# A change to a kernel

A Trainium2 kernel in Tile for eight cores. Each change is traced through the code before it is run; then its result is given, and at the end why.

## The inputs

From the reference program:

~~~python
kernel_name = 'mk_xattn_ffn_d1_seqx_r4_beda4d'
~~~

The reference program's inputs, by name, type and shape, before any split over the cores:

~~~text
x: bfloat16 [4, 512, 512]
ctx_1024: bfloat16 [4, 512, 256]
fside_BxSx2_0: bfloat16 [4, 512, 2]
L0_xattn_Wq: bfloat16 [512, 512]
L0_xattn_Wkv: bfloat16 [256, 1024]
L0_xattn_Wout: bfloat16 [512, 512]
L0_xattn_bout: bfloat16 [512]
L0_ffn_w1: bfloat16 [2048, 512]
L0_ffn_w2: bfloat16 [512, 2048]
L0_ffn_gamma: bfloat16 [512]
~~~

## The kernel

This version passes the check below.

~~~python
from contextlib import ExitStack
import ml_dtypes
import numpy as np
import concourse.bass as bass
import concourse.tile as tile
from concourse import mybir
from concourse.libnrt import PhysicalAddress, get_dma_mask_from_physical
F32 = mybir.dt.float32
F16 = mybir.dt.float16
BF = mybir.dt.bfloat16
ALU = mybir.AluOpType
ACT = mybir.ActivationFunctionType
AX = mybir.AxisListType
ENG = mybir.EngineType
MAGIC = 12582912.0
LIMIT = 240.0 * 240.0
GROUPS = [list(range(8))]
def input_shard_spec():
    b = ("core_a", "core_b")
    e = ("core_a", "core_b", "hbm")
    return {
        "x": (b, "hbm", None),
        "ctx_1024": (b, None, None),
        "fside_BxSx2_0": (b, None, None),
        "L0_ffn_w1": (e, None),
        "L0_ffn_w2": (None, e),
    }
def _consts():
    row = np.arange(128)
    bf = ml_dtypes.bfloat16
    f32c = np.zeros((128, 64), np.float32)
    f32c[:, 0:8] = np.tile(10000.0 ** (-np.arange(4) / 4.0) / (2 * np.pi), 2)[None, :]
    f32c[:, 8:12] = (row // 16 % 4)[:, None] == np.arange(4)[None, :]
    f32c[:, 12:20] = (row // 16)[:, None] == np.arange(8)[None, :]
    f32c[:, 24:56] = (row // 16)[:, None] == (np.arange(32) % 8)[None, :]
    f32c[:, 20] = 1e-11
    f32c[:, 21] = np.log(1e-5 / 127.0)
    sel = np.zeros((16, 2, 128), np.float32)
    d = row % 16
    sel[8 + d // 2, 0, row] = 1.0
    sel[d // 2, 1, row] = np.where(d % 2 == 0, -1.0, 1.0)
    both = np.concatenate([f32c, np.eye(128).astype(bf).view(np.float32)], axis=1)
    return both, sel.reshape(16, 256).astype(bf)
def kernel(tc, ins, outs):
    nc = tc.nc
    x, ctx, pos = ins["x"], ins["ctx_1024"], ins["fside_BxSx2_0"]
    Wq, Wkv, Wout = ins["L0_xattn_Wq"], ins["L0_xattn_Wkv"], ins["L0_xattn_Wout"]
    bout, w1, w2, gamma = ins["L0_xattn_bout"], ins["L0_ffn_w1"], ins["L0_ffn_w2"], ins["L0_ffn_gamma"]
    out = outs[0]
    f32c, selc = _consts()
    seld = nc.inline_tensor(selc, name="selc")
    f32d = nc.inline_tensor(f32c, name="f32c")
    V, P, S, T = nc.vector, nc.gpsimd, nc.scalar, nc.tensor
    with (
        tc.tile_pool(name="sb", bufs=1) as sb,
        tc.tile_pool(name="wk", bufs=2) as wk,
        tc.psum_pool(name="psq", bufs=2) as psq,
        tc.psum_pool(name="psu", bufs=1) as psu,
        tc.psum_pool(name="psm", bufs=1) as psm,
        ExitStack() as order_,
    ):
        every = {ENG.Activation, ENG.Pool, ENG.SP, ENG.DVE, ENG.PE}
        order_.enter_context(tc.manual_schedule(engines=every))
        def sbt(shape, dt, name):
            return sb.tile(shape, dt, name=name)
        once = {}
        def sb1(shape, dt, name):
            if name not in once:
                once[name] = sbt(shape, dt, name)
            return once[name]
        M = psm.tile([128, 512], F32, name="M")
        MK = [psm.tile([128, 512], F32, name=f"MK{i}") for i in range(2)]
        Ub = psu.tile([128, 512], F32, name="Ub")
        def mh(i, dt, n):
            return M[:, 256 * i : 256 * i + 256].bitcast(dt)[:, 0:n]
        ident16 = sbt([128, 128], F16, "ident16")
        both = sbt([128, 128], F32, "both")
        cst, ident = both[:, 0:64], both[:, 64:128].bitcast(BF)
        sel = sbt([16, 256], BF, "sel")
        pos6 = sbt([128, 6, 2], BF, "pos6")
        xt = sbt([128, 2, 512], BF, "xt")
        ct = sbt([128, 4, 256], BF, "ct")
        wq = [sbt([128, 4, 256], BF, f"wq{i}") for i in range(2)]
        wk_ = [sbt([128, 2, 256], BF, f"wk_{i}") for i in range(2)]
        wv = sbt([128, 2, 512], BF, "wv")
        wo = sbt([128, 4, 512], BF, "wo")
        w1s = sbt([128, 2, 512], BF, "w1s")
        w2s = sbt([128, 4, 256], BF, "w2s")
        gam = sbt([128, 512], BF, "gam")
        bob = sbt([128, 512], BF, "bob")
        xb = sbt([128, 2, 512], BF, "xb")
        wkvv = Wkv.rearrange("(c p) f -> p c f", p=128)
        wqv = Wq.rearrange("(c p) f -> p c f", p=128)
        S.dma_start(out=pos6[:, 0:4, :], in_=pos[0].rearrange("(p t) c -> p t c", t=4))
        pid = S.partition_id()
        S.dma_start(out=pos6[:, 4:6, :], in_=pos[0, bass.ds((pid % 2) * 256, 256), :].rearrange("(p t) c -> p t c", t=2))
        D = nc.sync.dma_start
        D(out=xt[:], in_=x[0].rearrange("(p t) f -> p t f", t=2))
        D(out=both[:], in_=f32d[:, :])
        D(out=ct[:], in_=ctx[0].rearrange("(p t) f -> p t f", t=4))
        D(out=sel[:], in_=seld[:, :])
        D(out=wk_[0][:], in_=wkvv[:, :, 0:256])
        D(out=wq[0][:], in_=wqv[:, :, 0:256])
        D(out=wv[:], in_=wkvv[:, :, 512:1024])
        D(out=wk_[1][:], in_=wkvv[:, :, 256:512])
        D(out=wq[1][:], in_=wqv[:, :, 256:512])
        D(out=w1s[:], in_=w1.rearrange("(c p) f -> p c f", p=128))
        D(out=w2s[:], in_=w2.rearrange("(c p) f -> p c f", p=128))
        D(out=wo[:], in_=Wout.rearrange("(c p) f -> p c f", p=128))
        D(out=bob[:], in_=bout[:].partition_broadcast(128))
        D(out=gam[:], in_=gamma[:].partition_broadcast(128))
        one = sbt([128, 1], F32, "one")
        blk = sbt([128, 8], BF, "blk")
        junk = sbt([128, 512], BF, "junk")
        vaug = sbt([128, 4, 32, 18], BF, "vaug")
        onesf = sbt([128, 128], F32, "onesf")
        maskb = sbt([128, 4, 128], BF, "maskb")
        warm = sbt([128, 512], BF, "warm")
        V.memset(warm[:], 0.0)
        V.memset(one[:], 0.0)
        V.memset(vaug[:, :, :, 16], 1.0)
        V.memset(onesf[:], 1.0)
        S.activation(junk[:, 0:1], one[:], ACT.Sin)
        for _ in range(7):
            T.matmul(Ub[:], lhsT=warm[:, 0:128], rhs=warm[:], start=True, stop=True)
        st = sbt([128, 2, 6], F32, "st")
        mv = sbt([128, 2, 2], F32, "mv")
        I32 = mybir.dt.int32
        def rsqrt_steps(y, hv, var, eps, half=0.5):
            tmp = sb1([128, 2], F32, "rsqrt")[:, 0 : y.free_size()]
            yield V.tensor_scalar(hv, var, eps, half, ALU.add, ALU.mult)
            yield V.tensor_scalar(y.bitcast(I32), hv.bitcast(I32), -0.5, float(0x5F3759DF - 2**22), ALU.mult, ALU.add)
            for _ in range(2):
                yield V.tensor_tensor(tmp, y, y, ALU.mult)
                yield V.tensor_tensor(tmp, tmp, hv, ALU.mult)
                yield V.scalar_tensor_tensor(y, tmp, 1.5, y, ALU.subtract, ALU.mult)
        def rsqrt(*a):
            for _ in rsqrt_steps(*a):
                pass
        hv = sbt([128, 2], F32, "hv")
        ys = sbt([128, 2], F32, "ys")
        xc = sbt([128, 2, 512], BF, "xc")
        turns = sbt([128, 6, 2, 8], F32, "turns")
        rnd = sbt([128, 6, 2, 8], F32, "rnd")
        tab = sbt([128, 6, 16], BF, "tab")
        def angles(lo, hi):
            n = hi - lo
            P.tensor_tensor(turns[:, lo:hi, 0, :].rearrange("p t (c j) -> p t c j", c=2), pos6[:, lo:hi, :].unsqueeze(3).to_broadcast([128, n, 2, 4]),
                            cst[:, 0:8].rearrange("p (c j) -> p c j", c=2).unsqueeze(1).to_broadcast([128, n, 2, 4]), ALU.mult)
            P.tensor_scalar(turns[:, lo:hi, 1, :], turns[:, lo:hi, 0, :], 0.25, None, ALU.add)
            tf, rf = (a[:, lo:hi].rearrange("p t s d -> p (t s d)") for a in (turns, rnd))
            P.tensor_scalar(rf, tf, MAGIC, MAGIC, ALU.add, ALU.subtract)
            P.tensor_tensor(rf, tf, rf, ALU.subtract)
        def sine(lo, hi):
            S.activation(tab[:, lo:hi].rearrange("p t d -> p (t d)"), rnd[:, lo:hi].rearrange("p t s d -> p (t s d)"), ACT.Sin, scale=2 * np.pi)
        def center(t):
            V.tensor_scalar(xc[:, t, :], xt[:, t, :], mv[:, t, 0:1], None, ALU.subtract)
        for t in range(2):
            V.bn_stats(st[:, t, :], xt[:, t, :])
        for t in range(2):
            V.bn_aggr(mv[:, t, :], st[:, t, :])
        angles(0, 4)
        angles(4, 6)
        rstd = rsqrt_steps(ys[:], hv[:], mv[:, :, 1], 1e-5)
        wks = [sbt([128, 2, 128], BF, "wks0")]
        wqs = [sbt([128, 4, 128], BF, "wqs0")]
        def swap(dst, src, g0, g1):
            a, b = 128 * (g0 % 2), 128 * (g0 % 2) + 128 * (g1 - g0)
            for i in range(2):
                P.tensor_copy(dst[g0 // 2][:, :, a + i : b : 2], src[g0 // 2][:, :, a + 1 - i : b : 2])
        kTa = sbt([128, 4, 512], BF, "kTa")
        qTa = sbt([128, 4, 256], BF, "qTa")
        qma = sbt([128, 16, 256], BF, "qma")
        kT = [kTa[:, g, :] for g in range(4)]
        qT = [qTa[:, g, :] for g in range(4)]
        qm = [qma[:, 4 * g : 4 * g + 4, :] for g in range(4)]
        def mul(nm, g, p, tb, s, n):
            hold[nm, g, s] = wk.tile([128, n], BF, name=f"m{nm}{s}")
            V.tensor_tensor(hold[nm, g, s][:], p, tb[:, s, :], ALU.mult)
        def kp(g, s, c0=0, c1=2):
            w = (wk_, wks)[s][g // 2]
            for c in range(c0, c1):
                T.matmul(MK[s][:], lhsT=w[:, c, 128 * (g % 2) : 128 * (g % 2) + 128], rhs=cT[:, c, :], start=c == 0, stop=c == 1)
        def km(g, s):
            mul("k", g, MK[s][:], tabk, s, 512)
        def ka(g):
            V.tensor_tensor(kT[g], hold["k", g, 0][:], hold["k", g, 1][:], ALU.add)
        def qp(g, s):
            w = (wq, wqs)[s][g // 2]
            for c in range(4):
                T.matmul(M[:, 256 * s : 256 * s + 256], lhsT=w[:, c, 128 * (g % 2) : 128 * (g % 2) + 128], rhs=xT[:, c, :], start=c == 0, stop=c == 3)
        def qm_(g, s):
            mul("q", g, M[:, 256 * s : 256 * s + 256], tabq, s, 256)
        def qa(g):
            V.tensor_tensor(qT[g], hold["q", g, 0][:], hold["q", g, 1][:], ALU.add)
        def mask(g, t, h0=0, h1=4, E=V):
            E.tensor_tensor(qm[g][:, h0:h1, 128 * t : 128 * t + 128],
                            qT[g][:, 128 * t : 128 * t + 128].unsqueeze(1).to_broadcast([128, h1 - h0, 128]), maskb[:, h0:h1, :], ALU.mult)
        hold, vps = {}, {}
        pairs = [i ^ 1 for i in range(32)]
        def kpc(g, i):
            c, o = i % 2, 256 * (i // 2)
            T.matmul(MK[0][:, o : o + 256], lhsT=wk_[g // 2][:, c, 128 * (g % 2) : 128 * (g % 2) + 128], rhs=cT[:, c, o : o + 256], start=c == 0, stop=c == 1)
        def qpc(g, c0, c1):
            for c in range(c0, c1):
                T.matmul(M[:, 0:256], lhsT=wq[g // 2][:, c, 128 * (g % 2) : 128 * (g % 2) + 128], rhs=xT[:, c, :], start=c == 0, stop=c == 3)
        def kmul(g, s):
            mul("k", g, MK[0][:], tabk, s, 512)
        def qmul(g, s):
            mul("q", g, M[:, 0:256], tabq, s, 256)
        def shuf(nm, g, n):
            hold[nm, g, 2] = wk.tile([128, n], BF, name=f"m{nm}2")
            V.stream_shuffle(hold[nm, g, 2][:].bitcast(I32), hold[nm, g, 1][:].bitcast(I32), pairs)
        def sub(nm, g, dst):
            V.tensor_tensor(dst[g], hold[nm, g, 0][:], hold[nm, g, 2][:], ALU.subtract)
        def vp(t, a):
            for c in range(2):
                T.matmul(a, lhsT=cT[:, c, 128 * t : 128 * t + 128], rhs=wv[:, c, :], start=c == 0, stop=c == 1)
            vps[t] = a
        def vev(t, E):
            E(vaug[:, t, :, 0:16], vps[t].rearrange("p (h d) -> p h d", d=16))
        Lt, Pt, U = {}, {}, {}
        order = [(0, 0), (1, 0), (0, 1), (1, 1), (0, 2), (0, 3), (1, 2), (1, 3)]
        steps = [(t, g, kt) for t, g in order for kt in range(4)]
        def qk(s):
            t, g, kt = steps[s]
            L = psq.tile([128, 2, 512], F32, name="L")
            for i in range(2):
                r = slice(64 * i, 64 * i + 64)
                T.matmul(L[:, i, :], lhsT=kTa[r, g, 128 * kt : 128 * kt + 128], rhs=qma[r, 4 * g : 4 * g + 4, 128 * t : 128 * t + 128],
                         start=True, stop=True)
            Lt[s] = L
        def ex(s):
            p = wk.tile([128, 8, 128], BF, name="Pt", bufs=3)
            S.activation(p[:].rearrange("p h q -> p (h q)"), Lt[s][:].rearrange("p a b -> p (a b)"), ACT.Exp, scale=0.25)
            Pt[s] = p
        def av(s):
            t, g, kt = steps[s]
            if kt == 0:
                U[t, g] = (MK[1], Ub)[s // 4 % 2][:, 0:136].rearrange("p (h d) -> p h d", d=17)
            for h in range(8):
                T.matmul(U[t, g][:, h, :], lhsT=Pt[s][:, h, :], rhs=vaug[:, kt, 8 * g + h, 0:17],
                         start=(kt == 0 and h == 0), stop=kt == 3, skip_group_check=True)
        an = sbt([128, 2, 512], BF, "an")
        aT = sbt([128, 4, 256], BF, "aT")
        def norm(t, g):
            u = U[t, g]
            rc = wk.tile([128, 8], F32, name="rc")
            V.reciprocal(rc[:], u[:, :, 16])
            V.tensor_tensor(an[:, t, 128 * g : 128 * g + 128].rearrange("p (h d) -> p h d", d=16), u[:, :, 0:16],
                            rc[:].unsqueeze(2).to_broadcast([128, 8, 16]), ALU.mult)
        def atr(t, g0, g1):
            bank = {(0, 2): MK[1], (0, 3): Ub, (1, 3): Ub}.get((t, g0))
            if bank is not None:
                pt = bank[:, 136 : 136 + 64 * (g1 - g0)].bitcast(BF).rearrange("p (g q) -> p g q", q=128)
            else:
                pt = mh(1, BF, 128 * (g1 - g0)).rearrange("p (g q) -> p g q", q=128)
            for g in range(g0, g1):
                T.transpose(pt[:, g - g0, :], an[:, t, 128 * g : 128 * g + 128], ident[:])
            hold["a", t, g0] = pt
        def aev(t, g0, g1):
            V.tensor_copy(aT[:, g0:g1, 128 * t : 128 * t + 128], hold["a", t, g0])
        sqk = sbt([128, 4, 512], BF, "sqk")
        sqq = sbt([128, 4, 256], BF, "sqq")
        flag = sbt([1, 1], mybir.dt.int32, "flag")
        def sq(g):
            P.tensor_tensor(sqk[:, g, :], kT[g], kT[g], ALU.mult)
            P.tensor_tensor(sqq[:, g, :], qT[g], qT[g], ALU.mult)
        mx = sbt([128, 2], BF, "mx")
        mxa = sbt([128, 2, 2], BF, "mxa")
        mx2 = sbt([1, 2], F32, "mx2")
        def bsq(g):
            bank = (Ub, MK[1])[g // 2]
            for t in range(6):
                src = sqk[:, g, 128 * t : 128 * t + 128] if t < 4 else sqq[:, g, 128 * (t - 4) : 128 * (t - 3)]
                o = 272 + 16 * t + 8 * (g % 2)
                T.matmul(bank[:, o : o + 8], lhsT=src, rhs=blk[:], start=True, stop=True)
        def bmax(i):
            bank = (Ub, MK[1])[i]
            V.tensor_reduce(mxa[:, 0, i : i + 1], bank[:, 272:336], AX.X, ALU.max)
            V.tensor_reduce(mxa[:, 1, i : i + 1], bank[:, 336:368], AX.X, ALU.max)
            if i == 1:
                V.tensor_tensor(mx[:], mxa[:, :, 0], mxa[:, :, 1], ALU.max)
        def bound(i):
            if i == 2:
                pt = mh(1, BF, 256)
                for j in range(2):
                    T.transpose(pt[0:1, 128 * j : 128 * j + 128], mx[:, j : j + 1], ident[:])
            else:
                V.tensor_reduce(mx2[:], mh(1, BF, 256)[0:1, :].rearrange("p (j q) -> p j q", j=2), AX.X, ALU.max)
                V.tensor_scalar(flag[:], mx2[:, 0:1], mx2[:, 1:2], LIMIT, ALU.mult, ALU.is_le)
        def with_max():
            fq = wk.tile([128, 256], BF, name="fq")
            fm = wk.tile([128, 1], F32, name="fm")
            fk = wk.tile([128, 512], BF, name="fk")
            fv = wk.tile([128, 4, 16], BF, name="fv")
            with tc.For_i(0, 32, 1) as h:
                V.tensor_copy(fm[:], cst[:, bass.ds(h + 24, 1)])
                V.tensor_scalar(fq[:], qTa[:, bass.ds(h // 8, 1), :].rearrange("p o q -> p (o q)"), fm[:], None, ALU.mult)
                V.tensor_copy(fk[:], kTa[:, bass.ds(h // 8, 1), :].rearrange("p o k -> p (o k)"))
                V.tensor_copy(fv[:], vaug[:, :, bass.ds(h, 1), 0:16].rearrange("p k o d -> p k (o d)"))
                for t in range(2):
                    l = MK[0]
                    T.matmul(l[:], lhsT=fq[:, 128 * t : 128 * t + 128], rhs=fk[:], start=True, stop=True)
                    nm = wk.tile([128, 1], F32, name="fnm")
                    sm = wk.tile([128, 1], F32, name="fsm")
                    rs = wk.tile([128, 1], F32, name="frs")
                    V.tensor_reduce(nm[:], l[:], AX.X, ALU.max)
                    V.tensor_scalar(nm[:], nm[:], -0.25, None, ALU.mult)
                    p = wk.tile([128, 512], BF, name="fp")
                    pT = wk.tile([128, 512], BF, name="fpT")
                    S.activation(p[:], l[:], ACT.Exp, bias=nm[:], scale=0.25, accum_out=sm[:])
                    pt = MK[1][:].bitcast(BF)[:, 0:512]
                    for k in range(4):
                        T.transpose(pt[:, 128 * k : 128 * k + 128], p[:, 128 * k : 128 * k + 128], ident[:])
                    V.tensor_copy(pT[:], pt)
                    u = M[:, 0:16]
                    for k in range(4):
                        T.matmul(u, lhsT=pT[:, 128 * k : 128 * k + 128], rhs=fv[:, k, :], start=k == 0, stop=k == 3)
                    V.reciprocal(rs[:], sm[:])
                    V.tensor_scalar(an[:, t, bass.ds(h * 16, 16)], u, rs[:], None, ALU.mult)
        W = {}
        ab = sbt([128, 2], F32, "ab")
        I16 = mybir.dt.int16
        wab = sbt([128, 2, 1024], BF, "wab")
        ones2 = sbt([128, 1], BF, "ones2")
        def wabs(i):
            w = (w1s if i == 0 else w2s)[:].rearrange("p a b -> p (a b)")
            V.tensor_scalar(wab[:, i, :].bitcast(I16), w.bitcast(I16), 0x7FFF, None, ALU.bitwise_and)
        def wsum(i):
            for j in range(8):
                T.matmul(M[:, 480 + i : 481 + i], lhsT=wab[:, i, 128 * j : 128 * j + 128], rhs=ones2[:], start=j == 0, stop=j == 7)
        def wkeep():
            V.tensor_copy(ab[:], M[:, 480:482])
        def wgather():
            aball = sbt([128, 8, 2], F32, "aball")
            with tc.collective(replica_groups=GROUPS, shared_outs=[aball[:]], sems=1) as cc:
                (recv,) = cc.sems
                inc = cc.remote_dma_broadcast_einops(aball[:], ab[:], remote_sem=recv, repeat="R p f -> S p R f")
                cc.wait_inc(recv, inc, acquire=[aball[:]])
            W["aball"] = aball
        mean = sbt([128, 2], F32, "mean")
        mean127 = sbt([128, 2], F32, "mean127")
        sc = sbt([128, 2], F32, "sc")
        lim = sbt([128, 2, 2], F32, "lim")
        part = sbt([128, 2], F32, "part")
        def wpart():
            V.tensor_reduce(part[:], W["aball"][:].rearrange("p r f -> p f r"), AX.X, ALU.add)
        def wtot():
            T.matmul(MK[1][:, 480:482], lhsT=onesf[:], rhs=part[:], start=True, stop=True)
        def wscale():
            V.tensor_scalar(mean[:], MK[1][:, 480:482], 1.0 / (2048 * 512), 1e-5, ALU.mult, ALU.max)
            V.reciprocal(sc[:], mean[:])
            for j, f in enumerate((1.25, -1.25)):
                V.tensor_scalar(lim[:, j, :], mean[:], f, None, ALU.mult)
            V.tensor_scalar(mean127[:], mean[:], 1.0 / 127.0, None, ALU.mult)
        def wclip(i):
            w = (w1s if i == 0 else w2s)[:].rearrange("p a b -> p (a b)")
            W["c", i] = wk.tile([128, 1024], BF, name="wc")
            V.tensor_scalar(W["c", i][:], w, lim[:, 0, i : i + 1], lim[:, 1, i : i + 1], ALU.min, ALU.max)
        def wround(i):
            W["r", i] = wk.tile([128, 1024], F16, name="wr")
            V.tensor_scalar(W["r", i][:], W["c", i][:], sc[:, i : i + 1], 1536.0, ALU.mult, ALU.add)
            W["t", i] = sbt([128, 1024], BF, f"wt{i}")
        def wtr(i, h, k):
            pt = M[:, 0:256].bitcast(F16)
            r = W["r", i]
            for j in (2 * k, 2 * k + 1):
                if i == 0:
                    c, o = 2 * h + j // 2, j % 2
                    src = r[:, 512 * o + 128 * c : 512 * o + 128 * c + 128]
                else:
                    src = r[:, 256 * j + 128 * h : 256 * j + 128 * h + 128]
                T.transpose(pt[:, 128 * j : 128 * j + 128], src, ident16[:])
        def wev(i, h):
            pt = M[:, 0:256].bitcast(F16)
            V.tensor_scalar(W["t", i][:, 512 * h : 512 * h + 512], pt, 1536.0, None, ALU.subtract)
        def wsend(i):
            ev = sbt([128, 8, 1024], BF, f"wt{i}all")
            with tc.collective(replica_groups=GROUPS, shared_outs=[ev[:]], sems=1) as cc:
                (recv,) = cc.sems
                inc = cc.remote_dma_broadcast_einops(ev[:], W["t", i][:], remote_sem=recv, repeat="R p f -> S p R f")
                cc.wait_inc(recv, inc, acquire=[ev[:]])
            W["all", i] = ev
        y2 = [sbt([128, 512], BF, f"y2{t}") for t in range(2)]
        F = {}
        def wouta(t):
            a = MK[t][:]
            T.matmul(a[:], lhsT=ident[:], rhs=xb[:, t, :], start=True, stop=True)
            F["y1p", t] = a
        def woutb(t, g, lo=0, hi=512):
            T.matmul(F["y1p", t][:, lo:hi], lhsT=aT[:, g, 128 * t : 128 * t + 128], rhs=wo[:, g, lo:hi], start=False, stop=g == 3, skip_group_check=True)
        def ln2a(t):
            a = F["y1p", t]
            F["y1", t] = sb1([128, 512], F32, f"y1_{t}")
            s6 = sb1([128, 6], F32, f"s6{t}")
            m2 = sb1([128, 2], F32, f"m2v{t}")
            lv = sb1([128, 1], F32, f"lv{t}")
            sinv = sb1([128, 1], F32, f"sinv{t}")
            V.bn_stats(s6[:], a[:])
            V.bn_aggr(m2[:], s6[:])
            F["ln", t] = m2, lv, sinv
        def ln2l(t):
            m2, lv, sinv = F["ln", t]
            S.activation(lv[:], m2[:, 1:2], ACT.Ln, bias=cst[:, 20:21], scale=1.0 + 1e-6)
        def ln2s(t):
            m2, lv, sinv = F["ln", t]
            S.activation(sinv[:], lv[:], ACT.Exp, scale=-0.5)
            if t == 0:
                return
            es = sb1([128, 1], F32, f"es{t}")
            S.activation(es[:], lv[:], ACT.Exp, scale=0.5, bias=cst[:, 21:22])
            F["es", t] = es
        def ln2g(t):
            a, m2 = F["y1p", t], F["ln", t][0]
            gz = sb1([128, 512], F32, f"gz{t}")
            am = sb1([128, 1], F32, f"am{t}")
            V.scalar_tensor_tensor(gz[:], a[:], m2[:, 0:1], gam[:], ALU.subtract, ALU.mult)
            V.tensor_reduce(am[:], gz[:], AX.X, ALU.max, apply_absolute_value=True)
            F["gz", t] = gz, am
        def ln2r(t):
            (gz, am), sinv = F["gz", t], F["ln", t][2]
            A = sb1([128, 1], F32, f"A{t}")
            rA = sb1([128, 1], F32, f"rA{t}")
            dq = sb1([128, 1], F32, f"dq{t}")
            V.tensor_scalar(A[:], am[:], sinv[:], 1e-5, ALU.mult, ALU.max)
            V.reciprocal(rA[:], A[:])
            V.scalar_tensor_tensor(rA[:], rA[:], 127.0, sinv[:], ALU.mult, ALU.mult)
            F["A", t] = A, rA, dq
        def ln2q(t):
            gz, (A, rA, dq) = F["gz", t][0], F["A", t]
            zq = sb1([128, 512], F16, f"zq{t}")
            V.tensor_scalar(zq[:], gz[:], rA[:], 1536.0, ALU.mult, ALU.add)
            F["zq", t], F["dq", t] = zq, dq
        def ln2d(t):
            V.tensor_scalar(F["dq", t][:], F["A", t][0][:], mean127[:, 0:1], None, ALU.mult)
        def ln2f(t):
            (gz, am), sinv = F["gz", t], F["ln", t][2]
            A = sb1([128, 1], F32, f"A{t}")
            rA = sb1([128, 1], F32, f"rA{t}")
            dq = sb1([128, 1], F32, f"dq{t}")
            zq = sb1([128, 512], F16, f"zq{t}")
            V.tensor_scalar(A[:], am[:], 1.0 / 127.0, F["es", t][:], ALU.mult, ALU.max)
            V.reciprocal(rA[:], A[:])
            for h in range(2):
                V.tensor_scalar(zq[:, 256 * h : 256 * h + 256], gz[:, 256 * h : 256 * h + 256], rA[:], 1536.0, ALU.mult, ALU.add)
            V.tensor_scalar(dq[:], A[:], sinv[:], mean[:, 0:1], ALU.mult, ALU.mult)
            F["zq", t], F["dq", t] = zq, dq
        def ztr2(t):
            for h, bank in enumerate((M, Ub)):
                zp = bank[:, 256:384].bitcast(F16).rearrange("p (c q) -> p c q", c=2)
                for c in range(2):
                    T.transpose(zp[:, c, :], F["zq", t][:, 128 * (2 * h + c) : 128 * (2 * h + c) + 128], ident16[:])
                F["zp", t, h] = zp
        def y1keep(t):
            S.copy(F["y1", t][:], F["y1p", t])
        def ztr(t):
            F["zp", t] = mh(1, F16, 512).rearrange("p (c q) -> p c q", c=4)
            for c in range(4):
                T.transpose(F["zp", t][:, c, :], F["zq", t][:, 128 * c : 128 * c + 128], ident16[:])
        def zev(t):
            zT = sb1([128, 4, 128], BF, f"zT{t}")
            if t == 0:
                V.tensor_scalar(zT[:], F["zp", t], 1536.0, None, ALU.subtract)
            else:
                for h in range(2):
                    V.tensor_scalar(zT[:, 2 * h : 2 * h + 2, :], F["zp", t, h], 1536.0, None, ALU.subtract)
            F["zT", t] = zT
            F["hh", t] = sb1([128, 2048], BF, f"hh{t}")
            F["hm", t] = sb1([128, 4], F32, f"hm{t}")
            F["hq", t] = sb1([128, 2048], F16, f"hq{t}")
            F["hT", t] = sb1([128, 16, 128], BF, f"hT{t}")
        def ffn1(t, b, c0=0, c1=4):
            w1v = W["all", 0][:].rearrange("p r (c o) -> p r c o", c=4)
            if b % 2 == 0 and ("hp", t, b // 2) not in F:
                F["hp", t, b // 2] = psq.tile([128, 2, 512], F32, name="hp", tag="L")
            for c in range(c0, c1):
                T.matmul(F["hp", t, b // 2][:, b % 2, :], lhsT=F["zT", t][:, c, :], rhs=w1v[:, 2 * b : 2 * b + 2, c, :], start=c == 0, stop=c == 3)
        def hpiece(t, b):
            return F["hh", t][:, 512 * b : 512 * b + 512]
        def gelu(t, b):
            S.activation(hpiece(t, b), F["hp", t, b // 2][:, b % 2, :], ACT.Gelu, scale=F["dq", t][:])
        def hred(t, i):
            V.tensor_reduce(F["hm", t][:, i : i + 1], hpiece(t, i), AX.X, ALU.max, apply_absolute_value=True)
        def hscale(t):
            hm = F["hm", t]
            A2 = sbt([128, 1], F32, f"A2{t}")
            rA2 = sbt([128, 1], F32, f"rA2{t}")
            dq2 = sbt([128, 1], F32, f"dq2{t}")
            V.tensor_reduce(A2[:], hm[:], AX.X, ALU.max)
            V.tensor_scalar(A2[:], A2[:], 1.0 / 127.0, 1e-5 / 127.0, ALU.mult, ALU.max)
            V.reciprocal(rA2[:], A2[:])
            for b in (2, 3, 0, 1):
                V.tensor_scalar(F["hq", t][:, 512 * b : 512 * b + 512], hpiece(t, b), rA2[:], 1536.0, ALU.mult, ALU.add)
            V.tensor_scalar(dq2[:], A2[:], mean[:, 1:2], None, ALU.mult)
            F["dq2", t] = dq2
        def htr(t, j):
            pt = F["pth", t, j] = MK[j][:].bitcast(F16).rearrange("p (c q) -> p c q", q=128)
            for c in range(8):
                o = 128 * (8 * j + c)
                T.transpose(pt[:, c, :], F["hq", t][:, o : o + 128], ident16[:])
        def hev(t, j, c0=0, c1=8):
            src, dst = F["pth", t, j][:, c0:c1, :], F["hT", t][:, 8 * j + c0 : 8 * j + c1, :]
            if j == 0:
                S.activation(dst, src, ACT.Copy, bias=-1536.0)
            else:
                V.tensor_scalar(dst, src, 1536.0, None, ALU.subtract)
        def ffn2(acc, t, c0, c1, lo=0, hi=512):
            w2v = W["all", 1][:].rearrange("p r (c o) -> p r c o", c=2)
            for i in range(c0, c1):
                c = (i + 8) % 16
                T.matmul(acc, lhsT=F["hT", t][:, c, :], rhs=w2v[:, c // 2, c % 2, lo:hi], start=i == 0, stop=i == 15)
        def yout(acc, t, lo=0, hi=512):
            V.scalar_tensor_tensor(y2[t][:, lo:hi], acc, F["dq2", t][:], F["y1", t][:, lo:hi], ALU.mult, ALU.add)
        pieces = [(0, 0, 256), (0, 256, 512), (1, 0, 256), (1, 256, 512)]
        gall = [sbt([128, 8, hi - lo], BF, f"gall{i}") for i, (t, lo, hi) in enumerate(pieces)]
        def to_rank0(arm):
            base = arm.logical - arm.logical % 8
            pas = [p for p in map(PhysicalAddress.from_phys, range(arm.pa.phys // 8 * 8, arm.pa.phys // 8 * 8 + 8))]
            rank = {p.to_logical() - base: p for p in pas}
            return arm.logical % 8, rank, lambda r: get_dma_mask_from_physical(rank[r].phys, rank[0].phys)
        ov = out[:].flatten_outer_dims().rearrange("(r p t) f -> p r t f", r=8, t=2)
        def send(cc, i):
            t, lo, hi = pieces[i]
            whole, slot, src = gall[i][:], lambda r: gall[i][:, r, :], y2[t][:, lo:hi]
            for arm in tc.SwitchCoreId([ENG.Pool, ENG.SP], n=128):
                me, rank, mask = to_rank0(arm)
                if me == 0:
                    cc.wait_entry_barrier(synchronizes=[whole])
                    D(out=ov[:, 0, t, lo:hi], in_=y2[t][:, lo:hi])
                    cc.wait_inc(cc.sems[i], sum(mask(r).bit_count() for r in range(1, 8)), acquire=[whole])
                    D(out=ov[:, 1:8, t, lo:hi], in_=gall[i][:, 1:8])
                else:
                    cc.remote_dma(slot(me), src, remote_sem=cc.sems[i], pid=rank[0].pnc, routing_id=rank[0].rid, dma_engine_mask=mask(me))
        vc = V.tensor_copy
        cT = sbt([128, 2, 512], BF, "cT")
        xT = sbt([128, 4, 256], BF, "xT")
        tabT = sbt([16, 6, 128], BF, "tabT")
        tabk = sbt([128, 2, 512], BF, "tabk")
        tabq = sbt([128, 2, 256], BF, "tabq")
        tabr = sbt([128, 2, 16], BF, "tabr")
        ptk = psq.tile([128, 2, 512], F32, name="ptab", tag="L")
        pc = psq.tile([128, 2, 512], F32, name="ptc", tag="L")
        px = [a.bitcast(BF)[:, 0:512].rearrange("p (c q) -> p c q", c=4) for a in (Ub[:], pc[:, 0, :])]
        pcb = [a[:].bitcast(BF)[:, 0:512] for a in (M, MK[1])]
        ptt = ptk[:, 0, :].bitcast(BF)[0:16, 0:512].rearrange("p (t k) -> p t k", t=4)
        pttq = pc[:, 1, :].bitcast(BF)[0:16, 0:256].rearrange("p (t k) -> p t k", t=2)
        ptq = pc[:, 0, :].rearrange("p (s q) -> p s q", s=2)
        swap(wks, wk_, 0, 1)
        swap(wqs, wq, 0, 1)
        P.tensor_copy(maskb[:], cst[:, 8:12].unsqueeze(2).to_broadcast([128, 4, 128]))
        P.tensor_copy(blk[:], cst[:, 12:20])
        P.tensor_copy(ident16[:], ident[:])
        P.memset(ones2[:], 1.0)
        for t in range(2):
            P.tensor_tensor(xb[:, t, :], xt[:, t, :], bob[:], ALU.add)
        sine(0, 4)
        def ctr(c):
            for t in range(4):
                T.transpose(pcb[c][:, 128 * t : 128 * t + 128], ct[:, t, 128 * c : 128 * c + 128], ident[:])
        def xtr(t):
            for c in range(4):
                T.transpose(px[t][:, c, :], xc[:, t, 128 * c : 128 * c + 128], ident[:])
        for t in range(2):
            center(t)
        ctr(0)
        ctr(1)
        xtr(0)
        for t in range(4):
            T.transpose(ptt[:, t, :], tab[:, t, :], ident[:])
        xtr(1)
        S.copy(cT[:, 0, :], pcb[0])
        for _ in range(3):
            next(rstd)
        vc(cT[:, 1, :], pcb[1])
        next(rstd)
        vc(tabT[:, 0:4, :], ptt)
        kp(0, 0, 0, 1)
        for s in range(2):
            T.matmul(ptk[:, s, :], lhsT=sel[:, 128 * s : 128 * s + 128], rhs=tabT[:, 0:4, :], start=True, stop=True)
        S.copy(xT[:, :, 0:128], px[0])
        sine(4, 6)
        S.preload_act_table_set("natural_log_exp_and_others")
        kp(0, 0, 1, 2)
        kp(0, 1)
        vp(0, Ub[:])
        for s in range(2):
            S.copy(tabk[:, s, :], ptk[:, s, :])
        for _ in rstd:
            pass
        for t in range(2):
            V.tensor_scalar(tabr[:, t, :], tab[:, 4 + t, :], ys[:, t : t + 1], None, ALU.mult)
        vc(xT[:, :, 128:256], px[1])
        for t in range(2):
            T.transpose(pttq[:, t, :], tabr[:, t, :], ident[:])
        qp(0, 0)
        S.copy(tabT[:, 4:6, :], pttq)
        km(0, 0)
        for s in range(2):
            T.matmul(ptq[:, s, :], lhsT=sel[:, 128 * s : 128 * s + 128], rhs=tabT[:, 4:6, :], start=True, stop=True)
        qp(0, 1)
        vev(0, S.copy)
        S.copy(tabq[:], ptq)
        km(0, 1)
        ka(0)
        va = psq.tile([128, 2, 512], F32, name="va", tag="L")
        vp(1, MK[1][:])
        vp(2, va[:, 0, :])
        vp(3, Ub[:])
        mq = [wk.tile([128, 256], BF, name=f"mq{s}") for s in range(2)]
        for t in range(2):
            o = slice(128 * t, 128 * t + 128)
            for s in range(2):
                V.tensor_tensor(mq[s][:, o], M[:, 256 * s + 128 * t : 256 * s + 128 * t + 128], tabq[:, s, o], ALU.mult)
            V.tensor_tensor(qT[0][:, o], mq[0][:, o], mq[1][:, o], ALU.add)
            if t == 0:
                mask(0, 0)
                qk(0)
                for k in range(1, 3):
                    vev(k, S.copy)
                vev(3, vc)
        qk(1)
        mask(0, 1)
        L = lambda f, *a: (lambda: f(*a))
        def rope(nm, g):
            f, n, dst = (kmul, 512, kT) if nm == "k" else (qmul, 256, qT)
            f(g, 1)
            f(g, 0)
            shuf(nm, g, n)
            sub(nm, g, dst)
        tasks = {}
        def task(name, eng, dur, fn, deps=(), at=0, bank=None, opens=None, closes=False):
            tasks[name] = (eng, dur, fn, list(deps), at, bank, opens, closes)
        def rope_tasks(g, at):
            for c in range(4):
                task(f"kp{g}{c}", "PE", 0.135, L(kpc, g, c), [f"kp{g}{c - 1}"] if c else [f"km{g - 1}"] if g > 1 else [], at + c // 2, "MK0", "MK0", c == 3)
            task(f"km{g}", "V", 1.2, lambda: (kmul(g, 1), kmul(g, 0)), [f"kp{g}3"], at, "MK0")
            task(f"kr{g}", "V", 0.8, lambda: (shuf("k", g, 512), sub("k", g, kT)), [f"km{g}"], at)
            for c in range(4):
                task(f"qp{g}{c}", "PE", 0.135, L(qpc, g, c, c + 1), [f"qp{g}{c - 1}"] if c else [f"qm{g - 1}"] if g > 1 else [], at + c // 2, "M", "M", c == 3)
            task(f"qm{g}", "V", 0.68, lambda: (qmul(g, 1), qmul(g, 0)), [f"qp{g}3"], at, "M")
            task(f"qr{g}", "V", 0.53, lambda: (shuf("q", g, 256), sub("q", g, qT)), [f"qm{g}"], at)
            task(f"mask{g}0", "V", 0.34, L(mask, g, 0), [f"qr{g}"], at)
            task(f"mask{g}1", "P", 1.1, L(mask, g, 1, 0, 4, P), [f"qr{g}"], at)
        def norm_task(i):
            task(f"n{i}", "V", 0.45, L(norm, *order[i]), [f"av{4 * i + 3}"], 0, ("MK1", "Ub")[i % 2])
        for i in range(7):
            norm_task(i)
        rope_tasks(1, 0)
        task("wabs", "V", 0.68, lambda: (wabs(0), wabs(1)), [], 1)
        for i in range(2):
            task(f"wsum{i}", "PE", 0.18, L(wsum, i), ["wabs"], 1, "M")
        task("wkeep", "V", 0.08, wkeep, ["wsum0", "wsum1"], 0, "M")
        task("gather", "P", 0.3, wgather, ["wkeep"])
        rope_tasks(2, 1)
        task("oa0", "PE", 0.27, L(wouta, 0), ["km3"], 12, "MK0", "MK0")
        task("at00", "PE", 0.14, L(atr, 0, 0, 2), ["n0", "n2", "wkeep"], 12, "M")
        task("ae00", "V", 0.2, L(aev, 0, 0, 2), ["at00"], 0, "M")
        for g in range(2):
            for h in range(2):
                task(f"ob0{g}{h}", "PE", 0.135, L(woutb, 0, g, 256 * h, 256 * h + 256), ["oa0", "ae00"], 13, "MK0")
        task("arrive", "X", 5.5, lambda: None, ["gather"])
        task("part", "V", 0.1, wpart, ["arrive"], 9, None)
        task("tot", "PE", 0.13, wtot, ["part", "n2"], 9, "MK1")
        task("scale", "V", 0.55, wscale, ["tot"], 9, "MK1")
        for i in range(2):
            task(f"clip{i}", "V", 0.46, L(wclip, i), ["scale"])
            task(f"round{i}", "V", 0.4, L(wround, i), [f"clip{i}"])
        rope_tasks(3, 4)
        task("sq0", "P", 1.73, L(sq, 0), ["mask11"], 5)
        for g in range(1, 4):
            task(f"sq{g}", "P", 1.73, L(sq, g), [f"qr{g}", f"kr{g}"], 8)
        for g in range(4):
            task(f"b{g}", "PE", 0.15, L(bsq, g), [f"av{15 + 4 * (g // 2)}", f"sq{g}"] + ([f"n{3 + g // 2}"]), 15, ("Ub", "MK1")[g // 2])
        for i in range(2):
            task(f"bm{i}", "V", 0.2 + 0.15 * i, L(bmax, i), [f"b{2 * i}", f"b{2 * i + 1}"] + ["bm0"] * i, 0, ("Ub", "MK1")[i])
        prev = "qm3"
        for i in range(2):
            for h in range(2):
                for k in range(2):
                    task(f"wt{i}{h}{k}", "PE", 0.14, L(wtr, i, h, k), [f"round{i}", prev], 14, "M")
                task(f"we{i}{h}", "V", 0.33, L(wev, i, h), [f"wt{i}{h}0", f"wt{i}{h}1"], 0, "M")
                prev = f"we{i}{h}"
            task(f"send{i}", "P", 0.3, L(wsend, i), [prev])
        task("at10", "PE", 0.14, L(atr, 1, 0, 2), ["n1", "n3", "ae00"], 17, "M")
        task("ae10", "V", 0.2, L(aev, 1, 0, 2), ["at10"], 0, "M")
        task("at02", "PE", 0.08, L(atr, 0, 2, 3), ["n4"], 17, "MK1")
        task("ae02", "V", 0.13, L(aev, 0, 2, 3), ["at02"], 0, "MK1")
        for h in range(2):
            task(f"ob02{h}", "PE", 0.135, L(woutb, 0, 2, 256 * h, 256 * h + 256), ["oa0", "ae02"], 18, "MK0")
        task("at03", "PE", 0.08, L(atr, 0, 3, 4), ["n5", "ae02"], 20, "Ub")
        task("ae03", "V", 0.13, L(aev, 0, 3, 4), ["at03"], 0, "Ub")
        for h in range(2):
            task(f"ob03{h}", "PE", 0.135, L(woutb, 0, 3, 256 * h, 256 * h + 256), [f"ob0{g}{i}" for g in range(3) for i in range(2)] + ["ae03"] + ["ob030"] * h, 20, "MK0", None, h == 1)
        task("l2a", "V", 0.8, L(ln2a, 0), ["ob031"], 0, "MK0")
        task("l2l", "S", 0.2, L(ln2l, 0), ["l2a"])
        task("l2s", "S", 0.1, L(ln2s, 0), ["l2l", "ex28"])
        task("l2g", "V", 1.35, L(ln2g, 0), ["l2a"], 0, "MK0")
        task("btr", "PE", 0.14, L(bound, 2), ["bm1", "ae10"], 0, "M")
        task("bflag", "V", 0.6, L(bound, 3), ["btr"], 0, "M")
        task("l2r", "V", 0.6, L(ln2r, 0), ["l2g", "l2s"])
        task("l2q", "V", 0.4, L(ln2q, 0), ["l2r"])
        task("zt", "PE", 0.27, L(ztr, 0), ["l2q", "bflag", "ae12"], 24, "M")
        task("at12", "PE", 0.08, L(atr, 1, 2, 3), ["n6", "ae03", "bflag"], 27, "M")
        task("ae12", "V", 0.13, L(aev, 1, 2, 3), ["at12"], 0, "M")
        task("oa1", "PE", 0.27, L(wouta, 1), ["n6"], 27, "MK1", "MK1")
        task("ob10", "PE", 0.27, L(woutb, 1, 0), ["oa1", "ae10"], 28, "MK1")
        task("ob11", "PE", 0.27, L(woutb, 1, 1), ["ob10"], 28, "MK1")
        def filler(s):
            bank = (MK[1], Ub)[max(s, 0) // 4 % 2]
            T.matmul(bank[:, 256:512], lhsT=warm[:, 0:128], rhs=warm[:, 0:256], start=False, stop=True, skip_group_check=True)
        def run():
            clock = {"PE": 20.45, "V": 21.71, "P": 21.86, "S": 20.35, "X": 0.0}
            done = {"qk0": 20.15, "qk1": 20.45}
            by = {f"qk{s}": "PE" for s in range(2)}
            last = {"M": {"V": 20.98}, "Ub": {"V": 20.58}}
            opened = {}
            left = list(tasks)
            core = [x for s in range(32) for x in ((("qk", s + 2),) if s + 2 < 32 else ()) + (("av", s),)]
            core.reverse()
            lat = 0.2
            def start(eng, deps, bank):
                t = max([clock[eng]] + [done[d] + (0.12 if by[d] == eng != "PE" else 0.0 if by[d] == eng else lat) for d in deps])
                for e, end in last.get(bank, {}).items():
                    if e != eng:
                        t = max(t, end + lat)
                return t
            def put(name, eng, t, dur, bank):
                clock[eng] = done[name] = t + dur
                by[name] = eng
                if bank:
                    last.setdefault(bank, {})[eng] = t + dur
            nex = 0
            spent = extra = seen = 0.0
            since = clock["PE"]
            while core or left or nex < 32:
                step = core[-1][1] - 2 * (core[-1][0] == "qk") if core else 32
                best = None
                for i, n in enumerate(left):
                    eng, dur, fn, deps, at, bank, opens, closes = tasks[n]
                    if at > step or any(d not in done for d in deps):
                        continue
                    if eng == "PE" and bank in opened and opened[bank] != n[:3]:
                        continue
                    t = start(eng, deps, bank)
                    if eng == "PE":
                        if core:
                            kind, s = core[-1]
                            cd = core_deps(kind, s)
                            if all(d in done for d in cd):
                                r = start("PE", cd, core_bank(kind, s))
                                late = t <= clock["PE"] + 0.02 and (n in ("at03", "ob030", "ob031", "btr") or step >= at + 3 and spent + dur < 0.3)
                                if not late and t + dur > r + 0.12:
                                    continue
                    key = (t, i)
                    if best is None or key < best[0]:
                        best = key, n
                c = None
                if core:
                    kind, s = core[-1]
                    cd = core_deps(kind, s)
                    if all(d in done for d in cd):
                        c = start("PE", cd, core_bank(kind, s))
                e = max(clock["S"], done[f"qk{nex}"] + 0.05) if nex < 32 and f"qk{nex}" in done else None
                if e is not None and (best is None or e < best[0][0]) and (c is None or e < c):
                    ex(nex)
                    put(f"ex{nex}", "S", e, 0.9, None)
                    nex += 1
                    continue
                if c is not None and (best is None or c < best[0][0]):
                    if kind == "qk":
                        seen = min(seen + 648 + extra * 1950 - (c - since) * 900, 300)
                        extra, since = 0.0, c
                        if seen < 0:
                            filler(s - 3)
                            seen += 256
                            clock["PE"] += 0.13
                            c = max(c, clock["PE"])
                    if kind == "av" and 28 <= s < 31:
                        filler(s)
                    core.pop()
                    (qk if kind == "qk" else av)(s)
                    spent = 0.0 if kind == "qk" else spent
                    put(f"{kind}{s}", "PE", c, 0.37 if kind == "qk" else 0.29, core_bank(kind, s))
                    continue
                assert best is not None, (left, core[-1:])
                n = best[1]
                eng, dur, fn, deps, at, bank, opens, closes = tasks[n]
                left.remove(n)
                fn()
                put(n, eng, best[0][0], dur, bank)
                spent += dur if eng == "PE" else 0.0
                extra += dur if eng == "PE" else 0.0
                if opens:
                    opened[bank] = n.replace("oa", "ob")[:3]
                if closes:
                    opened.pop(bank, None)
        def core_deps(kind, s):
            t, g, kt = steps[s]
            if kind == "av":
                return [f"ex{s}"] + ([f"n{s // 4 - 2}"] if s >= 8 else []) + (["scale"] if s >= 16 else []) + (["b0", "b1"] if s >= 20 else []) + (["ae02", "b2", "b3"] if s >= 24 else []) + (["ae03"] if s >= 28 else [])
            return [f"ex{s - 2}"] + ([f"kr{g}", f"mask{g}{t}"] if g else [])
        def core_bank(kind, s):
            return ("MK1", "Ub")[s // 4 % 2] if kind == "av" else None
        run()
        safe = nc.values_load(flag[:], min_val=0, max_val=1)
        with tc.If(safe == 0, preferred_fallthrough_block=False):
            with_max()
            for t in range(2):
                n = 4 - t
                atr(t, 0, n)
                aev(t, 0, n)
                wouta(t)
                for g in range(4 - 2 * t):
                    woutb(t, g)
            V.tensor_copy(U[1, 3][:, :, 0:16], an[:, 1, 384:512].rearrange("p (h d) -> p h d", d=16))
            V.memset(U[1, 3][:, :, 16], 1.0)
            ln2a(0)
            m2, lv, sinv = F["ln", 0]
            V.tensor_scalar(m2[:, 1:2], m2[:, 1:2], 1.0 + 1e-6, None, ALU.mult)
            rsqrt(sinv[:], lv[:], m2[:, 1:2], 1e-11)
            ln2g(0)
            ln2r(0)
            ln2q(0)
            ztr(0)
        with tc.collective(replica_groups=GROUPS, shared_outs=[g_[:] for g_ in gall], sems=4) as cc:
            y1keep(0)
            norm(*order[7])
            zev(0)
            atr(1, 3, 4)
            aev(1, 3, 4)
            woutb(1, 2)
            woutb(1, 3)
            ffn1(0, 0)
            ln2d(0)
            ln2a(1)
            ln2l(1)
            ln2s(1)
            S.activation(junk[:, 0:1], one[:], ACT.Gelu)
            for b in range(1, 3):
                ffn1(0, b)
            ffn1(0, 3, 0, 1)
            ln2g(1)
            for b in range(2):
                gelu(0, b)
            ln2f(1)
            ztr2(1)
            ffn1(0, 3, 1, 4)
            for b in range(2, 4):
                gelu(0, b)
            y1keep(1)
            zev(1)
            for b in range(4):
                hred(0, b)
            hscale(0)
            for b in range(2):
                ffn1(1, b)
            for b in range(2):
                gelu(1, b)
            ffn1(1, 2)
            ffn1(1, 3, 0, 3)
            htr(0, 1)
            ffn1(1, 3, 3, 4)
            for b in range(2, 4):
                gelu(1, b)
            hred(1, 0)
            hev(0, 1, 0, 4)
            hev(0, 1, 4, 8)
            htr(0, 0)
            hev(0, 0, 0, 4)
            hev(0, 0, 4, 8)
            for b in range(1, 4):
                hred(1, b)
            hscale(1)
            acc = [Ub[:, 0:256], M[:, 0:256], *(psq.tile([128, 512], F32, name=f"acc{i}", tag="L")[:, 0 : hi - lo] for i, (t, lo, hi) in enumerate(pieces[2:]))]
            def second(i, c0, c1):
                t, lo, hi = pieces[i]
                ffn2(acc[i], t, c0, c1, lo, hi)
            def result(i):
                yout(acc[i], *pieces[i])
                send(cc, i)
            second(0, 0, 8)
            second(1, 0, 8)
            second(0, 8, 16)
            result(0)
            htr(1, 1)
            second(1, 8, 14)
            hev(1, 1, 0, 4)
            hev(1, 1, 4, 8)
            htr(1, 0)
            hev(1, 0, 0, 4)
            hev(1, 0, 4, 8)
            second(1, 14, 16)
            result(1)
            second(2, 0, 16)
            result(2)
            t, lo, hi = pieces[3]
            mid = (lo + hi) // 2
            for a, l, h in ((acc[3], lo, mid), (MK[0], mid, hi)):
                ffn2(a[:, 0 : h - l], t, 0, 16, l, h)
                yout(a[:, 0 : h - l], t, l, h)
            send(cc, 3)
~~~

## The check

Each version is built for the chip and then run in the instruction-level simulator with its race detector on. The run must end, and the outputs must be finite and agree with the reference within bounds. A version can fail by a data race, a semaphore race, a deadlock, NaN or inf, wrong values, a read of memory that it has not written, or a refusal by the build. The simulator fills memory that was never written with NaN and refuses most reads of bytes that still belong to an earlier tile. Tile gives a tile its slot at its first write; tiles of one tag take their slots in the order in which the code first writes them, while other ready work may be reordered; a deadlock over slots is found when the kernel is built.

## Change 1, to the kernel above

~~~diff
--- before.py
+++ after.py
@@ -140,27 +140,26 @@
         hv = sbt([128, 2], F32, "hv")
         ys = sbt([128, 2], F32, "ys")
         xc = sbt([128, 2, 512], BF, "xc")
-        turns = sbt([128, 6, 2, 8], F32, "turns")
-        rnd = sbt([128, 6, 2, 8], F32, "rnd")
         tab = sbt([128, 6, 16], BF, "tab")
-        def angles(lo, hi):
+        def angles(E, lo, hi):
             n = hi - lo
-            P.tensor_tensor(turns[:, lo:hi, 0, :].rearrange("p t (c j) -> p t c j", c=2), pos6[:, lo:hi, :].unsqueeze(3).to_broadcast([128, n, 2, 4]),
-                            cst[:, 0:8].rearrange("p (c j) -> p c j", c=2).unsqueeze(1).to_broadcast([128, n, 2, 4]), ALU.mult)
-            P.tensor_scalar(turns[:, lo:hi, 1, :], turns[:, lo:hi, 0, :], 0.25, None, ALU.add)
-            tf, rf = (a[:, lo:hi].rearrange("p t s d -> p (t s d)") for a in (turns, rnd))
-            P.tensor_scalar(rf, tf, MAGIC, MAGIC, ALU.add, ALU.subtract)
-            P.tensor_tensor(rf, tf, rf, ALU.subtract)
-        def sine(lo, hi):
-            S.activation(tab[:, lo:hi].rearrange("p t d -> p (t d)"), rnd[:, lo:hi].rearrange("p t s d -> p (t s d)"), ACT.Sin, scale=2 * np.pi)
+            turns = sbt([128, n, 2, 8], F32, f"turns{lo}")
+            rnd = sbt([128, n, 2, 8], F32, f"rnd{lo}")
+            tf, rf = (a[:].rearrange("p t s d -> p (t s d)") for a in (turns, rnd))
+            yield E.tensor_tensor(turns[:, :, 0, :].rearrange("p t (c j) -> p t c j", c=2), pos6[:, lo:hi, :].unsqueeze(3).to_broadcast([128, n, 2, 4]),
+                                  cst[:, 0:8].rearrange("p (c j) -> p c j", c=2).unsqueeze(1).to_broadcast([128, n, 2, 4]), ALU.mult)
+            yield E.tensor_scalar(turns[:, :, 1, :], turns[:, :, 0, :], 0.25, None, ALU.add)
+            yield E.tensor_scalar(rf, tf, MAGIC, MAGIC, ALU.add, ALU.subtract)
+            yield E.tensor_tensor(rf, tf, rf, ALU.subtract)
+            yield S.activation(tab[:, lo:hi].rearrange("p t d -> p (t d)"), rf, ACT.Sin, scale=2 * np.pi)
         def center(t):
             V.tensor_scalar(xc[:, t, :], xt[:, t, :], mv[:, t, 0:1], None, ALU.subtract)
         for t in range(2):
             V.bn_stats(st[:, t, :], xt[:, t, :])
         for t in range(2):
             V.bn_aggr(mv[:, t, :], st[:, t, :])
-        angles(0, 4)
-        angles(4, 6)
+        for _ in angles(P, 0, 4):
+            pass
         rstd = rsqrt_steps(ys[:], hv[:], mv[:, :, 1], 1e-5)
         wks = [sbt([128, 2, 128], BF, "wks0")]
         wqs = [sbt([128, 4, 128], BF, "wqs0")]
@@ -554,7 +553,6 @@
         P.memset(ones2[:], 1.0)
         for t in range(2):
             P.tensor_tensor(xb[:, t, :], xt[:, t, :], bob[:], ALU.add)
-        sine(0, 4)
         def ctr(c):
             for t in range(4):
                 T.transpose(pcb[c][:, 128 * t : 128 * t + 128], ct[:, t, 128 * c : 128 * c + 128], ident[:])
@@ -565,25 +563,28 @@
             center(t)
         ctr(0)
         ctr(1)
-        xtr(0)
         for t in range(4):
             T.transpose(ptt[:, t, :], tab[:, t, :], ident[:])
-        xtr(1)
+        for t in range(2):
+            xtr(t)
         S.copy(cT[:, 0, :], pcb[0])
+        angq = angles(V, 4, 6)
         for _ in range(3):
+            next(angq)
             next(rstd)
+        next(angq)
+        vc(tabT[:, 0:4, :], ptt)
+        next(rstd)
         vc(cT[:, 1, :], pcb[1])
-        next(rstd)
-        vc(tabT[:, 0:4, :], ptt)
         kp(0, 0, 0, 1)
         for s in range(2):
             T.matmul(ptk[:, s, :], lhsT=sel[:, 128 * s : 128 * s + 128], rhs=tabT[:, 0:4, :], start=True, stop=True)
-        S.copy(xT[:, :, 0:128], px[0])
-        sine(4, 6)
+        next(angq)
         S.preload_act_table_set("natural_log_exp_and_others")
         kp(0, 0, 1, 2)
         kp(0, 1)
         vp(0, Ub[:])
+        S.copy(xT[:, :, 0:128], px[0])
         for s in range(2):
             S.copy(tabk[:, s, :], ptk[:, s, :])
         for _ in rstd:
~~~

### Trace

1. Hunks in order.
 - Hunk 1: the shared `turns`/`rnd` [128,6,2,8] go. `angles(E, lo, hi)` becomes a generator of five yields with its own SBUF tiles `turns{lo}` and `rnd{lo}`, and the fifth yield is the Sin into `tab[:, lo:hi]`. `angles(P, 0, 4)` is drained in place; the Pool call for 4..6 goes.
 - Hunk 2: `sine(0, 4)` goes, its work now coming from hunk 1.
 - Hunk 3, PE: the `tab` transposes into `ptt` (`ptk`, tag "L") move ahead of `xtr(0)` (Ub), and `xtr(1)` (`pc`) stays after them.
 - Hunk 3, V: the angle steps for 4..6 interleave with `rstd`, and the copies to `tabT` and `cT[:, 1, :]` swap.
 - Hunk 3, S: `sine(4, 6)` becomes `next(angq)`, and `S.copy(xT[:, :, 0:128], px[0])` moves from before the Sin to after `vp(0, Ub[:])`.

2. Generator count for 0..4. The `for _ in angles(P, 0, 4)` loop runs mult, add 0.25, MAGIC, subtract and Sin, five in all. `tab[:, 0:4, :]` is therefore written before the transposes `tab[:, t, :]`, t = 0..3. Its inputs `pos6[:, 0:4]` and `cst` come from DMAs issued earlier.

3. Generator count for 4..6. Three trips of the loop give mult, add 0.25 and MAGIC; the fourth `next(angq)` gives the subtract; the fifth gives the Sin into `tab[:, 4:6, :]`. The reader `V.tensor_scalar(tabr[:, t, :], tab[:, 4 + t, :], ...)` follows the fifth. No StopIteration occurs, since all five values come from yields. `rstd` has 2 + 2*3 = 8 steps; four are taken early, and `for _ in rstd` takes the other four before `ys` is read, so the count is unchanged.

4. Are the V operands legal? bf16 `pos6` times fp32 `cst` goes into an fp32 tile, all in SBUF and starting at partition 0, so the two inputs share a quadrant, which the Trainium skill asks of a two-input Vector instruction. The MAGIC add and subtract run in fp32, which matches the skill's fp32 compute. Each read of an earlier result on V is a tile dependency that Tile waits on. The names `turns0`, `rnd0`, `turns4` and `rnd4` are distinct, and total bytes are the same: 4*16*4 + 2*16*4 against 6*16*4, for each array.

5. Slot order of tag "L". Before the change the first writes were `ptk` (tab transposes) and then `pc` (`xtr(1)`). After it the order is still `ptk`, then `pc`; `xtr(0)` between them writes Ub, of another pool. `va` is third with two slots and takes the one released by `ptk`, whose last reads are the `tabk` copies on S. Those copies come before `vp(2, va...)` in the code and for their data need only the `sel` matmuls. No cycle shows here.

6. Swapped V copies. `vc(tabT[:, 0:4, :], ptt)` precedes the `sel` matmuls, and `vc(cT[:, 1, :], pcb[1])` precedes `kp(0, 0, 1, 2)`. `kp(0, 0, 0, 1)` reads only `cT[:, 0, :]`, which S copies earlier. `kp(0, 1)` and `vp(0)` read both halves, both written by then. This place closes.

7. Moved copy of `px[0]`: is Ub still holding the transposed x? The definition is `px = [a.bitcast(BF)[:, 0:512]... for a in (Ub[:], pc[:, 0, :])]`, so `px[0]` is bytes 0..1023 of Ub on every partition. `xtr(0)` writes four 128-column bf16 transposes there. Next on PE to touch Ub is `vp(0, Ub[:])`:
 `T.matmul(a, lhsT=cT[:, c, 128 * t : ...], rhs=wv[:, c, :], start=c == 0, stop=c == 1)`.
 With t = 0 and a 512-column fp32 output it covers all 2048 bytes of the bank; c = 0 has `start` and overwrites, c = 1 adds. In the new code `S.copy(xT[:, :, 0:128], px[0])` is traced after both.

8. Could ordering save the copy? Dependencies are derived from the traced order. The copy is a later reader of Ub, so it is made to wait for the vp matmuls, the latest writers. PE's own order is fixed by `manual_schedule` over all five engines, and the Trainium skill states that matmuls start and complete in program order. The copy therefore deterministically reads V projections. It is an ordered read of written bytes in the same tile, so neither a race nor a stale-tile refusal. S waiting for `vp(0)` makes no cycle: `vp(0)` needs `cT` and `wv`, both independent of the copy.

9. What is read? Each fp32 word of v is viewed as two bf16 elements. Element 128c + q of partition p becomes `xT[p, c, q]`. Odd q takes the high half, a truncated v value of moderate size. Even q takes the low 16 mantissa bits, whose top bits act as sign and exponent. After 256 accumulated products these bits are close to random, so about 1 in 256 has exponent 255 (NaN or inf), and many others reach 1e30 and above. A column with even q contracts over 4*128 = 512 such values in `qp(0, 0)`: the chance that it holds no special value is about exp(-2), or 0.14. Over 64 even columns, many are NaN; others are huge.

10. Does the bad value stay hidden? `qp` reads all of `xT`, so `qT` for tile t = 0 holds NaN; `mask`, `qk` and `ex` pass it into `an[:, 0, ...]`. The bound flag may choose `with_max`, but that path reads the same `qTa`. `wouta`/`woutb` carry NaN into `y1p`, and `y1keep` copies it to the residual `y1`, added in `yout`. Clamping in quantization cannot remove it from the residual.

11. Remaining order. `vev(0, S.copy)` still reads Ub before `vp(3, Ub[:])`, so V itself stays correct. The `xT[:, :, 128:256]` half still comes from `pc`, read before `ptq` overwrites it.

12. Weighing. The lost `px[0]` is certain on every schedule. Finite wrong values would follow from odd columns alone, but the low-half reinterpretation brings NaN or inf into q at its first use. No race, hang or build refusal was found ahead of it. The forecast is a failure with NaN or inf.

Verdict before the run: it produces NaN or inf (chance of passing: 2 in 100).

### Result

The version produced NaN or inf.

~~~text
concourse.bass_interp.WorkerFailure: Worker process crashed during simulation: 1 (exit code 1), 2 (exit code 1), 3 (exit code 1), 4 (exit code 1), 5 (exit code 1), 6 (exit code 1), 7 (exit code 1), 8 (exit code 1)
Worker 1 raised bass_rust.NonfiniteError: Ub_114 has 118 nan elements, 0.1800537109375%
(The other workers' errors are in this exception's `raised`, and on stderr.)
~~~

## Trying a fix

Steps 7 to 9 found it. `Ub_114 has 118 nan elements` fits 128 × 512 = 65536 bf16 elements of `px[0]`, 0.18005 percent; about 32768 / 256 = 128 was due. The copy to `xT` must precede `vp(0, Ub[:])`; moving it one line keeps the new order on S.

~~~diff
--- before.py
+++ after.py
@@ -584,6 +584,6 @@
         kp(0, 0, 1, 2)
         kp(0, 1)
+        S.copy(xT[:, :, 0:128], px[0])
         vp(0, Ub[:])
-        S.copy(xT[:, :, 0:128], px[0])
         for s in range(2):
             S.copy(tabk[:, s, :], ptk[:, s, :])
~~~

The copy now reads the output of `xtr(0)`, and `vp(0)` waits for that read before overwriting Ub. The new wait makes no cycle: S has first `cT[:, 0, :]` and the Sin for 4..6, which need only earlier transposes and V steps, none of them behind `vp(0)`. Each engine keeps the changed order. The other banks, M, `MK[1]`, `ptk` and `pc`, are read before they are reused. A small risk remains of a fault hidden by the early stop. Chance of passing: 95 in 100.

The patched version passed the check.

The pass confirms that `vp(0, Ub[:])` had replaced `px[0]` before its copy, and that the moved line suffices in the simulator; the patched version was not run on a chip. It cures the fault and adds only the wait of `vp(0)` for that read. The PE can no longer run `vp(0)` ahead of the Sin on S. Any place after `xtr(0)` and before `vp(0, Ub[:])` would serve, such as before `next(angq)`.

## Why change 1 failed

Tile takes dependencies from the written order, so a copy written after an overwrite of its bank waits for the overwrite and reads it. Before the change, `S.copy(xT[:, :, 0:128], px[0])` stood ahead of `sine(4, 6)` and `vp(0, Ub[:])`, so the overwrite waited for the copy. A chip would be harmed too: the same ordered read fills half of `xT` with reinterpreted V projections (not run).

The trace in hindsight. The forecast was right, for the right cause. Steps 7 and 8 decided it, and step 9's estimate of 1 in 256 fits the reported count.

Step 12 names a later place than the run reached in "brings NaN or inf into q at its first use": the first non-finite data reported is in Ub, likely at the copy, before `qp(0, 0)`. Step 10's downstream path is not shown by the run. The patched version passes with the generators, the slot order and the swapped copies of steps 2 to 6 kept, and with the moved copy still behind the Sin on S. It shows no fault in that combination; no run tested one of those hunks alone.

To carry over. When an evacuation copy is moved, find the bank behind its view, here `px[0]` in `Ub`, and check that no instruction writes the bytes of that view between the producer and the copy's new place.
